# Pool-engine set-up of the value and key buffers in the attention block

A Trainium2 kernel in raw Bass, reviewed for correctness before it was run.

## The reference

~~~python
import numpy as np
import jax
import jax.numpy as jnp
def _softmax(x, axis=-1):
    return jax.nn.softmax(x, axis=axis)
def _gelu(x):
    return jax.nn.gelu(x, approximate=True)
def _silu(x):
    return jax.nn.silu(x)
def _sigmoid(x):
    return jax.nn.sigmoid(x)
def _layernorm(x, axis=-1, eps=1e-5):
    m = jnp.mean(x, axis=axis, keepdims=True)
    v = jnp.var(x, axis=axis, keepdims=True)
    return (x - m) / jnp.sqrt(v + eps)
def _scatter_add(tgt, idx, src, axis=0):
    return tgt.at[idx].add(src)
def _segment_sum(src, seg, n):
    return jax.ops.segment_sum(src, seg, n)
kernel_name = 'mk_adj_preln_d2_adj_128_7e5ce6'
def setup_inputs(seed: int = 0):
    np.random.seed(seed)
    _w = jnp.asarray
    def _rec_inputs():
        import jax
        import jax.numpy as jnp
        _gk = jax.random.key(seed)
        x = -0.000929 + 1 * jax.random.normal(jax.random.fold_in(_gk, 1), (3327, 128), jnp.float32)
        _w = (1.0 + jnp.arange(3327, dtype=jnp.float32)) ** -0.5
        _w = _w / _w.mean()
        _pij = jnp.clip(0.00120228 * _w[:, None] * _w[None, :], 0.0, 1.0)
        _a = jax.random.uniform(jax.random.fold_in(_gk, 2), (3327, 3327)) < _pij
        _a = jnp.logical_or(_a, jnp.eye(3327, dtype=bool))
        _af = _a.astype(jnp.float32)
        _af = _af * jax.random.uniform(jax.random.fold_in(_gk, 3), (3327, 3327), jnp.float32, 0.05, 1)
        adj = _af
        return x, adj
    x, adj = _rec_inputs()
    def _L0_gnn_setup():
        import jax, jax.numpy as jnp
        import numpy as np
        N = 8192
        F = 128
        key = jax.random.key(seed)
        k1, k2, k3 = jax.random.split(key, 3)
        x = jax.random.normal(k1, (N, F), dtype=jnp.float32)
        adj = jax.random.uniform(k2, (N, N), dtype=jnp.float32)
        limit = float(np.sqrt(6.0 / (F + F)))
        weight = jax.random.uniform(k3, (F, F), dtype=jnp.float32, minval=-limit, maxval=limit)
        return {'x': x, 'adj': adj, 'weight': weight}
    _L0_gnn_all = _L0_gnn_setup()
    _L0_gnn_in = {k: v for k, v in _L0_gnn_all.items() if k in ('weight', )}
    del _L0_gnn_all
    def _L1_gnn_setup():
        import jax, jax.numpy as jnp
        import numpy as np
        N = 1024
        D = 128
        H = 8
        key = jax.random.key(seed)
        ks = jax.random.split(key, 7)
        s = (D * H) ** (-0.5)
        return {'x': jax.random.normal(ks[0], (N, D), dtype=jnp.float32), 'spatial_encoding': jax.random.normal(ks[1], (N, N), dtype=jnp.float32), 'edge_encoding': jax.random.normal(ks[2], (N, N), dtype=jnp.float32), 'Wq': jax.random.normal(ks[3], (D * H, D), dtype=jnp.float32) * s, 'Wk': jax.random.normal(ks[4], (D * H, D), dtype=jnp.float32) * s, 'Wv': jax.random.normal(ks[5], (D * H, D), dtype=jnp.float32) * s, 'Wo': jax.random.normal(ks[6], (D, D * H), dtype=jnp.float32) * s}
    _L1_gnn_all = _L1_gnn_setup()
    _L1_gnn_in = {k: v for k, v in _L1_gnn_all.items() if k in ('Wq', 'Wk', 'Wv', 'Wo', )}
    del _L1_gnn_all
    return {
        "x": x,
        "adj": adj,
        "L0_gnn_weight": _L0_gnn_in["weight"],
        "L1_gnn_Wq": _L1_gnn_in["Wq"],
        "L1_gnn_Wk": _L1_gnn_in["Wk"],
        "L1_gnn_Wv": _L1_gnn_in["Wv"],
        "L1_gnn_Wo": _L1_gnn_in["Wo"],
    }
def reference(x, adj, L0_gnn_weight, L1_gnn_Wq, L1_gnn_Wk, L1_gnn_Wv, L1_gnn_Wo):
    import jax
    import jax.numpy as jnp
    def _L0_gnn_ref(x, adj, weight):
        import jax, jax.numpy as jnp
        import numpy as np
        N = 8192
        F = 128
        n = adj.shape[0]
        adj_hat = adj + jnp.eye(n, dtype=adj.dtype)
        deg = jnp.sum(adj_hat, axis=1)
        d_inv_sqrt = (deg + 1e-08) ** (-0.5)
        support = d_inv_sqrt[:, None] * adj_hat * d_inv_sqrt[None, :]
        out = jnp.matmul(jnp.matmul(support, x), weight)
        return jax.nn.relu(out)
    def _L1_gnn_ref(x, spatial_encoding, edge_encoding, Wq, Wk, Wv, Wo):
        import jax, jax.numpy as jnp
        import numpy as np
        N = 1024
        D = 128
        H = 8
        n, d = x.shape
        h = Wq.shape[0] // d
        scale = d ** (-0.5)
        q = (x @ Wq.T).reshape(d, n, h)
        k = (x @ Wk.T).reshape(d, n, h)
        v = (x @ Wv.T).reshape(d, n, h)
        a = jnp.einsum('dnh,dmh->dnm', q, k) * scale
        a = a + spatial_encoding + edge_encoding
        a = jax.nn.softmax(a, axis=2)
        out = jnp.einsum('dnm,dmh->dnh', a, v)
        out = out.reshape(n, h * d)
        return out @ Wo.T
    h = jnp.maximum(_layernorm(x, axis=-1), 0.0)
    x = x + _L0_gnn_ref(h, adj, L0_gnn_weight)
    h = jnp.maximum(_layernorm(x, axis=-1), 0.0)
    x = x + _L1_gnn_ref(h, adj, adj, L1_gnn_Wq, L1_gnn_Wk, L1_gnn_Wv, L1_gnn_Wo)
    return x
_drawn_inputs = setup_inputs
def setup_inputs(seed=0):
    import zlib
    import numpy as np
    out = dict(_drawn_inputs(seed))
    spreads = {}
    factors = {'L1_gnn_Wq': 8.0, 'L1_gnn_Wk': 8.0, 'L1_gnn_Wv': 6.345, 'L1_gnn_Wo': 8.0}
    for name, (base, spread) in spreads.items():
        noise = np.random.default_rng([zlib.crc32(name.encode()), seed]).standard_normal(out[name].shape)
        drawn = base * np.exp(spread * noise) if base else spread * noise
        out[name] = jnp.asarray(drawn.astype(out[name].dtype))
    for name, factor in factors.items():
        out[name] = (out[name] * factor).astype(out[name].dtype)
    return out
~~~

## The kernel before

This version failed with a data race:

~~~text
RaceCondition: Serialization hazard (Pool instruction with Q7 core 6 writing SBUF partitions 96-111 then Pool instruction with Q7 core 0 writing SBUF partitions 96-111): the earlier instruction is Pool instruction #117 and engine Pool is only synchronized with Pool instructions through #115 when the current instruction issues; two Q7 cores both reading, or both writing, the same 16 SBUF partitions at the same time can corrupt data and hang the Pool engine (seen on trn2 hardware). Make the Pool engine wait for the earlier instruction's completion before it issues the current one.
Earlier instruction:
I-17669 :  PL Memset out=[dt.float32@v_pad_set+152:[[6656, 128], [256, 26], [32, 4]]] mode=Const constant=1065353216  update:S[s_vz]++1
Current instruction:
I-17670 :  PL Memset out=[dt.float16@k_res_set+1277952:[[13312, 32], [3328, 4], [1, 1152]]] mode=Const constant=21504  update:S[s_kz1]++1
~~~

Parts that the change does not touch are left out, as marked.

~~~python
import concourse.bass as bass
from concourse import mybir
from contextlib import ExitStack
def graph_layers_kernel(nc, x, adj, w0, wq, wk, wv, wo, out):
    fp32 = mybir.dt.float32
    fp16 = mybir.dt.float16
    ACT = mybir.ActivationFunctionType
    ALU = mybir.AluOpType
    AX = mybir.AxisListType
    N, F = x.shape
    P = 128
    NT = (N + P - 1) // P
    NP = NT * P
    LAST = N - (NT - 1) * P
    H = wq.shape[0] // F
    HEADS = F
    GH = 8
    NG = HEADS // GH
    WB = 416
    HW = WB // 2
    NBL = NP // WB
    XC = 416
    XB = 64
    XG = 13
    LEAD = 184
    EU = 160
    XT = 4
    RB = 3
    ORDER = ("xy01v", "0xy1v", "0x1y", "x0y1v", "x01yv", "v0xy1v", "x01y", "0vxy1", "0xy1v", "0xy1V", "0xy1", "0xyV1")
    FULL = ("0xy1", "0xy1V") * 6
    HELD = 14
    FIRST = 24
    LATER = (1, 0, 1)
    AK = 12
    QR = 8
    PIECES = ((0, 9), (9, 18), (18, 26))
    KR = 52
    XR = 40
    GP = NP * P
    HALF_SCALE = float(F) ** -0.5 / 2
    MAX_STEP = 64.0
    FAR = -1.0e30
    LOW = -3.0e38
    EPS = 1e-5
    def dram(name, shape, dt):
        return nc.dram_tensor(name, shape, dt)
# ... lines 47 to 80 left out
    with top:
        gate[0] = top.enter_context(nc.semaphore("s_gate"))
        def open_(ctx):
            return (lambda n, s, d: ctx.enter_context(nc.sbuf_tensor(n, s, d)),
                    lambda n, s, d: ctx.enter_context(nc.psum_tensor(n, s, d)),
                    lambda n: ctx.enter_context(nc.semaphore(n)))
        with ExitStack() as shared:
# ... lines 88 to 96 left out
            X = [pb(f"X{i}", [P, 2, 512], fp32) for i in range(2)]
# ... lines 98 to 108 left out
            OFF = (0, 3, 6)
            SPAN = 3 * NBL * NT * 4
            END = NBL * NT * 4
            def max_bias(sp, x, gi):
                c, t = gi // 2, gi % 2
                r0 = x * 256 + t * P
                n = min(P, N - r0)
                src = adj[r0:r0 + n, c * 2 * XC:(c + 1) * 2 * XC] if c < 3 else adj_tail[r0:r0 + n, :]
                sp.dma_start(adj_row[gi % 4][0:n], src).then_inc(s_ar[gi % 4], 16)
            def max_queries(sp, g, x, buf):
# ... lines 119 to 201 left out
            with ExitStack() as c1:
# ... lines 203 to 279 left out
                GROUPS = [(4 * i, min(4, NT - 4 * i)) for i in range((NT + 3) // 4)]
                GN = len(GROUPS)
# ... lines 282 to 295 left out
                with nc.Block() as block:
                    @block.sync
                    def _(sp):
                        def load(t, second):
                            s, r0 = slot(t), t * P
                            if t == NT - 1:
                                sp.dma_start(row[s][0:112, 0:N], adj[r0:r0 + 112, :]).then_inc(s_ll, 16)
                                sp.dma_start(row[s][112:LAST, 0:N], adj[r0 + 112:N, :]).then_inc(s_ll, 16)
                            else:
                                sp.dma_start(row[s][:, 0:N], adj[r0:r0 + P, :]).then_inc(s_ld[s], 16)
                        sp.sem_inc(s_st, 64)
                        sp.sem_inc(s_mx, 64 * 24)
# ... lines 308 to 310 left out
                        for i in range(NT):
# ... lines 312 to 316 left out
                            if i == RB - 1:
                                sp.dma_start(w0s[:], w0[:, :]).then_inc(s_in, 16)
                                for j, rows in enumerate((wq.rearrange("(b h) f -> b h f", h=H), wk.rearrange("(b h) f -> b h f", h=H),
                                                          wv.rearrange("(j p) f -> p j f", p=P))):
                                    sp.dma_start(wst[:, j, :, :], rows).then_inc(s_w, 16)
# ... lines 322 to 606 left out
                                        pe.wait_ge(s_ev[n % 2], n // 2)
                                    g0, m = GROUPS[g]
                                    for i in range(m):
                                        last = nc.tensor.transpose(tr[n % 2][:, i * P:(i + 1) * P], row[slot(t)][:, (g0 + i) * P:(g0 + i + 1) * P], ident[:])
                                    last.then_inc(s_trp[n % 2], 1)
                                if t >= 1 and g >= 4:
                                    project(t, g - 4, 0)
                                for u in units_at(t, g):
                                    maximum(pe, 0, u, 1, END * NG)
                                    maximum(pe, 0, u, 0, END * NG)
                                if g == 0 and t >= 1:
                                    products(t - 1, GN - 1)
                                elif g and t < NT:
                                    products(t, g - 1)
                                if t >= 1 and g == 1:
                                    pe.wait_ge(s_agc, t)
                                    if t >= 2:
                                        pe.wait_ge(s_vc, 2 * t - 2)
                                    nc.tensor.matmul(upd, aggs[(t - 1) % 2][:], w0s[:], start=True, stop=True).then_inc(s_u, 1)
                                if t >= 1 and g == 3:
                                    pe.wait_ge(s_h2, t)
                                    nc.tensor.transpose(hTp, h2[:], ident[:]).then_inc(s_ht, 1)
                                if t >= 1 and g >= 4:
                                    project(t, g - 4, 1)
            with ExitStack() as c4:
                sb, pb, sem = open_(c4)
                k_res = sb("k_res", [P, GH // 2, NP], fp16)
                q_blk = [sb(f"q_blk{i}", [P, GH // 2, WB], fp16) for i in range(2)]
                adj_key = [sb(f"adj_key{i}", [P, WB], fp32) for i in range(AK)]
                v_pad = sb("v_pad", [P, NT, GH, 32], fp32)
                prob = [sb(f"prob{i}", [P, 4, WB], fp32) for i in range(QR)]
                o_sb = [sb(f"o_sb{i}", [P, WB], fp32) for i in range(2)]
                O = pb("O", [P, 512], fp32)
                S = [pb(f"S{i}", [P, 512], fp32) for i in range(3)]
                s_set = sem("s_set")
                s_vz = sem("s_vz")
                s_kz = [sem(f"s_kz{i}") for i in range(2)]
                s_z = sem("s_z")
                s_s = [sem(f"s_s{i}") for i in range(3)]
                s_e = [sem(f"s_e{i}") for i in range(3)]
                s_b = [sem(f"s_b{i}") for i in range(3)]
                s_ak = [sem(f"s_ak{i}") for i in range(AK)]
                s_pv = sem("s_pv")
                s_oc = sem("s_oc")
                s_os = [sem(f"s_os{i}") for i in range(2)]
                s_kr = [sem(f"s_kr{i}") for i in range(len(PIECES))]
                s_v = [sem(f"s_v{i}") for i in range(len(PIECES))]
                s_qp = [sem(f"s_qp{i}") for i in range(2)]
                def fill_of(j, d):
                    b = j % 3
                    return 8 * (j - b) + 3 * (OFF[b] + d) + b
                def job_of(f):
                    i = f // 3 - OFF[f % 3]
                    return (3 * (i // 8) + f % 3, i % 8) if i >= 0 else (-1, 0)
                in_block = [sorted(((fill_of(NT * n + s, 4 * q + 3), s, q) for s in range(NT) for q in range(2))) for n in range(3)]
                at_rank = [[(s, q) for _, s, q in rows] for rows in in_block]
                rank_at = [{sq: r for r, sq in enumerate(rows)} for rows in at_rank]
                def quad_of(rank):
                    n = rank // (2 * NT)
                    s, q = at_rank[n % 3][rank % (2 * NT)]
                    return NT * n + s, q
                def rank_of(j, q):
                    n = j // NT
                    return 2 * NT * n + rank_at[n % 3][(j % NT, q)]
                BORN = {(0, 0): 0, (2, 1): 7, (1, 0): 2, (0, 1): 3, (2, 0): 4, (1, 1): 5}
                BACK = {0: (0, 0, 0), 1: (2, 1, -1), 2: (1, 0, 0), 3: (0, 1, 0), 4: (2, 0, 0), 5: (1, 1, 0)}
                def born(j, q):
                    return 6 * (j // 3) + BORN[(j % 3, q)]
                def born_at(c):
                    b, q, back = BACK[c % 6]
                    return 3 * (c // 6 + back) + b, q
                def place(h):
                    cycle, i = (h + HELD) // 12, (h + HELD) % 12
                    fills = done = 0
                    for letter in "".join(ORDER):
                        fills += letter in "01"
                        done += " vV".index(letter) if letter in "vV" else 0
                        if done > i:
                            return 24 * cycle + fills
                    return 24 * cycle + 24
                AFTER = HELD + 2
                LATE = FIRST + 4
                def maxima_needed(n):
                    return XG * (n // NBL) + -(-((n % NBL + 1) * WB) // (2 * P))
                def spans(eng, first, last, body):
                    with eng.Fori(0, NG // 3) as k:
                        body(k, first, first + SPAN, 4 * SPAN)
                    body(NG // 3, first, last, END)
                def group_values(eng, g, piece):
                    r0, r1 = PIECES[piece]
                    for c in range(2):
                        for d in range(4):
                            eng.dma_start(v_pad[:, r0:r1, 4 * c + d, 16 * c:16 * c + H],
                                         v_heads[:, r0:r1, ds(g * GH + (4 * c + d), 1), :].rearrange("p t d h -> p (t d) h")).then_inc(s_v[piece], 16)
                with nc.Block() as block:
                    @block.sync
                    def _(sp):
                        def group_keys(g, piece):
                            r0, r1 = PIECES[piece]
                            cols = slice(r0 * P, r1 * P)
                            for rg in range(2):
                                base = 64 * rg
                                sp.dma_start(k_res[base:base + 16, :, cols], k_pairs[0:16, ds(g * 4, 4), rg, cols]).then_inc(s_kr[piece], 16)
                                sp.dma_start(k_res[base + 16:base + 24, :, cols], k_pairs[0:8, ds(g * 4, 4), rg, cols]).then_inc(s_kr[piece], 16)
                                n = 3 + rg
                                sp.dma_start(k_res[base + 24:base + 40, 4 - n:4, cols], k_pairs[0:16, ds(g * 4, n), 1 - rg, cols]).then_inc(s_kr[piece], 16)
                                sp.dma_start(k_res[base + 40:base + 48, 4 - n:4, cols], k_pairs[0:8, ds(g * 4, n), 1 - rg, cols]).then_inc(s_kr[piece], 16)
                        def queries(g, bl, par):
                            cols = slice(bl * WB, (bl + 1) * WB)
                            for rg in range(2):
                                base = 64 * rg
                                sp.dma_start(q_blk[par][base:base + 8, :, :], q_pairs[0:8, ds(g * 4, 4), rg, cols]).then_inc(s_qp[par], 16)
                                sp.dma_start(q_blk[par][base + 8:base + 24, :, :], q_pairs[0:16, ds(g * 4, 4), rg, cols]).then_inc(s_qp[par], 16)
                                n = 3 + rg
                                sp.dma_start(q_blk[par][base + 24:base + 32, 4 - n:4, :], q_pairs[16:24, ds(g * 4, n), 1 - rg, cols]).then_inc(s_qp[par], 16)
                                sp.dma_start(q_blk[par][base + 32:base + 48, 4 - n:4, :], q_pairs[16:32, ds(g * 4, n), 1 - rg, cols]).then_inc(s_qp[par], 16)
                        def keys_bias(s, bl, buf):
                            sp.dma_start(adj_key[buf][:], adjT[s * P:(s + 1) * P, bl * WB:(bl + 1) * WB]).then_inc(s_ak[buf], 16)
                        def load_maxima(third, bl, par):
                            cols = slice(bl * WB, (bl + 1) * WB)
                            for rg in range(2):
                                base = 64 * rg + 48
                                n = 3 + rg
                                sp.dma_start(q_blk[par][base:base + 2, :, :], m_pairs[third, 0:2, :, rg, cols]).then_inc(s_mx, 16)
                                sp.dma_start(q_blk[par][base + 2:base + 4, 4 - n:4, :], m_pairs[third, 2:4, 0:n, 1 - rg, cols]).then_inc(s_mx, 16)
                        def store_out(g, bl, par):
                            n = WB if bl < NBL - 1 else WB - 1
                            for d in range(GH):
                                row = 32 * (d % 4) + 16 * (d // 4)
                                sp.dma_start(o_heads[:, ds(g * GH + d, 1), bl * WB:bl * WB + n].rearrange("r d m -> r (d m)"), o_sb[par][row:row + H + 1, 0:n]).then_inc(s_os[par], 16)
                        def tick(k, p, end):
                            u = LEAD + p
                            jobs = end // 4
                            def fills_done(j):
                                for a in (j - 2, j - 1, j):
                                    wait(sp, s_s[a % 3], k * (SPAN // 3 * 2) + (8 * (a // 3) + 8))
                            max_loads(sp, k, u, end)
                            if p >= 4 and p % 4 == 0 and p // 4 + AK - 1 < jobs:
                                j = p // 4 + AK - 1
                                wait(sp, s_b[j % 3], k * (SPAN // 12) + ((j - AK) // 3 + 1))
                                keys_bias(j % NT, j // NT % NBL, j % AK)
                            for n in range(p // 104, p // 104 + 4):
                                if n < 0 or n * NT >= jobs:
                                    continue
                                if p == 104 * (n - 1) + 12:
                                    if n >= 2:
                                        fills_done(NT * (n - 1) - 1)
                                    queries(k * 3 + n // NBL, n % NBL, n % 2)
                                if p == max(64 * maxima_needed(n) + 15 - LEAD, 104 * (n - 1) + 13):
                                    wait(sp, s_st, k * (64 * 39) + (64 * maxima_needed(n) + 64))
                                    if n >= 2:
                                        fills_done(NT * (n - 1) - 1)
                                    wait(sp, s_mx, k * (64 * 24) + (64 * n + 64 * 24))
                                    load_maxima(n // NBL % 3, n % NBL, n % 2)
                            for g in (p // END, p // END + 1):
                                if g < 1 or g * END >= end:
                                    continue
                                for piece, (r0, r1) in enumerate(PIECES):
                                    j = NT * (NBL * g - 1) + r1 - 1
                                    if p == 4 * j + 15:
                                        fills_done(j)
                                        group_keys(k * 3 + g, piece)
                                    if p == AFTER + 2 * rank_of(j, 1) + 5:
                                        wait(sp, s_pv, k * SPAN + (2 * rank_of(j, 1) + 2 + 32))
                                        group_values(sp, k * 3 + g, piece)
                            if (p - AFTER) % 104 == 2 and p > AFTER + 2:
                                n = (p - AFTER) // 104 - 1
                                wait(sp, s_oc, k * 24 + (n + 2))
                                store_out(k * 3 + n // NBL, n % NBL, n % 2)
                        for j in range(AK):
                            keys_bias(j, 0, j)
                        wait(sp, s_set, 3)
                        queries(0, 0, 0)
                        wait(sp, s_st, 64 * maxima_needed(0) + 64)
                        load_maxima(0, 0, 0)
                        for piece in range(len(PIECES)):
                            for rg in range(2):
                                wait(sp, s_kz[rg], piece + 1)
                            group_keys(0, piece)
                        for p in range(EU - LEAD, LATE):
                            tick(0, p, END * NG)
                        def body(k, first, last, end):
                            for p0 in range(first, last, 104):
                                if isinstance(k, int):
                                    for p in range(p0, min(p0 + 104, last)):
                                        tick(k, p, end)
                                else:
                                    with sp.Fori(0, 1) as z:
                                        now = sp.snap(k + z)
                                        for p in range(p0, p0 + 104):
                                            tick(now, p, end)
                        spans(sp, LATE, AFTER + END + 3, body)
                        for par in range(2):
                            wait(sp, s_os[par], 64 * NG * NBL + 128)
                    @block.gpsimd
                    def _(pool):
                        pool.memset(v_pad[:], 0.0).then_inc(s_vz, 1)
                        wait(pool, s_vz, 1)
                        pool.memset(v_pad[:, :, 0:4, 8:9], 1.0).then_inc(s_vz, 1)
                        pool.memset(v_pad[:, :, 4:8, 24:25], 1.0).then_inc(s_vz, 1)
                        for r0, r1 in PIECES:
                            pool.memset(k_res[96:P, :, r0 * P:r1 * P], MAX_STEP).then_inc(s_kz[1], 1)
                        with pool.Fori(EU // P, NG * XG // 2) as k:
                            for p in range(2):
                                max_planes(pool, 2 * k + p, p)
                    @block.scalar
                    def _(act):
                        act.sem_inc(s_oc, 1)
                        for par in range(2):
                            act.sem_inc(s_os[par], 128)
                        def bias(k, j):
                            if j >= 3:
                                act.wait_ge(s_e[j % 3], k * (SPAN // 3 * 2) + 8 * (j // 3))
                            act.wait_ge(s_ak[j % AK], k * (16 * SPAN // 4 // AK) + 16 * (j // AK + 1))
                            nc.scalar.activation(S[j % 3][:, 0:WB], adj_key[j % AK][:], ACT.Copy).then_inc(s_b[j % 3], 1)
                        def exponential(k, f, jobs):
                            j, d = job_of(f)
                            if j < 0 or j >= jobs:
                                return
                            b = j % 3
                            c = born(j, d // 4)
                            if d % 4 == 0:
                                act.wait_ge(s_pv, k * SPAN + (2 * rank_of(*born_at(c - QR)) + 2 + 32))
                            act.wait_ge(s_s[b], k * (SPAN // 3 * 2) + (8 * (j // 3) + d + 1))
                            nc.scalar.activation(prob[c % QR][:, d % 4, :], S[b][:, 0:WB], ACT.Exp, scale=2.0).then_inc(s_e[b], 1)
                        zero = mk[0][32:64, 0, 0:1].to_broadcast((32, GH // 2))
                        for r0, r1 in PIECES:
                            nc.scalar.activation(k_res[32:64, :, r0 * P:r1 * P], zero.unsqueeze(2).to_broadcast((32, GH // 2, (r1 - r0) * P)), ACT.Copy, bias=MAX_STEP).then_inc(s_kz[0], 1)
                        act.wait_ge(s_vz, 3)
                        for piece in range(len(PIECES)):
                            group_values(act, 0, piece)
                        act.wait_ge(s_z, 3)
                        for j in range(3):
                            bias(0, j)
                        def turn(k, f, jobs):
                            for late in range(2):
                                j, d = job_of(f - late)
                                if d == GH - 1 and LATER[j % 3] == late and j + 3 < jobs:
                                    bias(k, j + 3)
                        for f in range(2 * FIRST):
                            exponential(0, f, END)
                            turn(0, f, END)
                        copied = {place(104 * (n + 1) - 1): n for n in range(3 * NBL)}
                        def body(k, first, last, end):
                            for f in range(2 * first, 2 * last):
                                if f in copied:
                                    n = copied[f]
                                    act.wait_ge(s_pv, k * SPAN + (104 * (n + 1) + 32))
                                    act.wait_ge(s_os[n % 2], k * (128 * 12) + 128 * (n // 2 + 1))
                                    nc.scalar.activation(o_sb[n % 2][:], O[:, 0:WB], ACT.Copy).then_inc(s_oc, 1)
                                exponential(k, f, end // 4)
                                turn(k, f, end // 4)
                        spans(act, FIRST, FIRST + END, body)
                    @block.vector
                    def _(dve):
                        for b in range(2):
                            nc.vector.memset(q_blk[b][:], 0.0).then_inc(s_set, 1)
                        nc.vector.memset(k_res[0:32, 0:1, :], 0.0).then_inc(s_set, 1)
                        for v in range(EU, NG * XG * XB):
                            sweep(dve, v)
                        max_reduce(dve, NG * XG - 1)
                        max_turn(dve, NG * XG - 1)
                    @block.tensor
                    def _(pe):
                        pe.sem_inc(s_pv, 32)
                        pe.wait_ge(s_set, 2)
                        for b in range(3):
                            nc.tensor.matmul(S[b][:, 0:WB], q_blk[1][0:64, 0, 0:P], q_blk[1][0:64, 1, :], start=True, stop=True).then_inc(s_z, 1)
                        def scores(k, f, jobs):
                            j, d = job_of(f)
                            if j < 0 or j >= jobs:
                                return
                            b = j % 3
                            n, s = j // NT, j % NT
                            if d == 0:
                                if s == 0:
                                    pe.wait_ge(s_qp[n % 2], k * (128 * 12) + 128 * (n // 2 + 1))
                                    pe.wait_ge(s_mx, k * (64 * 24) + (64 * (n + 1) + 64 * 24))
                                if n % NBL == 0:
                                    for piece, (r0, r1) in enumerate(PIECES):
                                        if s == r0:
                                            pe.wait_ge(s_kr[piece], k * (128 * 3) + 128 * (n // NBL + 1))
                                pe.wait_ge(s_b[b], k * (SPAN // 12) + (j // 3 + 1))
                            else:
                                pe.wait_ge(s_e[b], k * (SPAN // 3 * 2) + (8 * (j // 3) + d))
                            base = 64 * (d % 2)
                            nc.tensor.matmul(S[b][:, 0:WB], k_res[base:base + KR, d // 2, s * P:(s + 1) * P], q_blk[n % 2][base:base + KR, d // 2, :],
                                             start=False, stop=True, skip_group_check=True).then_inc(s_s[b], 1)
                        def values(k, half, n_halves):
                            if half < 0:
                                return
                            rank, h = half // 2, half % 2
                            dense = n_halves == 2
                            j, q = quad_of(rank)
                            n, s = j // NT, j % NT
                            first = rank % (2 * NT) == 0 and h == 0
                            if first:
                                pe.wait_ge(s_oc, k * 24 + (n + 1))
                            if h == 0:
                                if n % NBL == 0 and q == 0:
                                    for piece, (r0, r1) in enumerate(PIECES):
                                        if s == r0:
                                            pe.wait_ge(s_v[piece], k * (128 * 3) + 128 * (n // NBL + 1))
                                pe.wait_ge(s_e[j % 3], k * (SPAN // 3 * 2) + (8 * (j // 3) + 4 * q + 4))
                            cols = slice(0, WB) if dense else slice(HW * h, HW * h + HW)
                            for d in range(4):
                                done = nc.tensor.matmul(O[32 * d:32 * d + 32, cols], v_pad[:, s, 4 * q + d, :], prob[born(j, q) % QR][:, d, cols],
                                                        start=first, stop=True, skip_group_check=True)
                            done.then_inc(s_pv, 2 if dense else 1)
                        for u in range(EU, LEAD):
                            maximum(pe, 0, u, 1, END * NG)
                            maximum(pe, 0, u, 0, END * NG)
                        def cycle(k, c, end, order):
                            half = 12 * c - HELD
                            for i, step in enumerate(order):
                                p = 12 * c + i
                                for letter in step:
                                    if letter in "01":
                                        scores(k, 2 * p + int(letter), end // 4)
                                    elif letter in "xy":
                                        maximum(pe, k, LEAD + p, 1 if letter == "x" else 0, end)
                                    else:
                                        wide = 2 if letter == "V" else 1
                                        if half < end:
                                            values(k, half, wide)
                                        half += wide
                        for c in range(FIRST // 12):
                            cycle(0, c, END * NG, ORDER)
                        def body(k, first, last, end):
                            for c in range(first // 12, last // 12):
                                cycle(k, c, end, FULL if (c - first // 12) % 26 == 1 else ORDER)
                        spans(pe, FIRST, FIRST + END + 8, body)
        with ExitStack() as c5:
            sb, pb, sem = open_(c5)
            fill = sb("fill", [H + 1, P], fp32)
            ident = sb("ident3", [P, P], fp32)
            wo_s = sb("wo_s", [F, P, H], fp32)
            wo_T = sb("wo_T", [P, H, F], fp32)
            x1s = sb("x1s", [P, NT, F], fp32)
            res = sb("res", [P, NT, F], fp32)
            oh_in = [sb(f"oh_in{i}", [P, H + 1, P], fp32) for i in range(2)]
            rec = [sb(f"rec{i}", [P, P], fp32) for i in range(2)]
            oh_T = [sb(f"oh_T{i}", [P, H, P], fp32) for i in range(2)]
            tr = [[pb(f"etr{i}{j}", [P, 512], fp32) for j in range(2)] for i in range(2)]
            pr = [pb(f"epr{i}", [P, 512], fp32) for i in range(2)]
            s_set = sem("s_eset")
            s_z = sem("s_ez")
            s_w = sem("s_ew")
            s_oh = sem("s_eoh")
            s_in = [sem(f"s_ein{i}") for i in range(2)]
            s_tr = [[sem(f"s_etr{i}{j}") for j in range(2)] for i in range(2)]
            s_tc = [[sem(f"s_etc{i}{j}") for j in range(2)] for i in range(2)]
            s_pr = [sem(f"s_epr{i}") for i in range(2)]
            s_ad = [sem(f"s_ead{i}") for i in range(2)]
            s_re = sem("s_ere")
            s_no = [sem(f"s_eno{i}") for i in range(2)]
            s_out = sem("s_eout")
            with nc.Block() as block:
                @block.sync
                def _(sp):
                    wait(sp, s_z, 1)
                    sp.dma_start(oh_t.ap()[:, N * P:GP], fill[:]).then_inc(s_oh, 16)
                    sp.dma_start(wo_s[:], wo.rearrange("f (b h) -> f b h", h=H)).then_inc(s_w, 16)
                    sp.dma_start(x1s[:], x1_rows).then_inc(s_w, 16)
                    wait(sp, s_oh, 16)
                    with sp.Fori(0, NT // 2) as k:
                        for s in range(2):
                            for j in range(2):
                                wait(sp, s_tr[s][j], k + (2 if s == 0 else 1))
                            sp.dma_start(oh_in[s][:], oh_rows[ds((2 * k + s) * P, P), :, :]).then_inc(s_in[s], 16)
                    for s in range(2):
                        wait(sp, s_ad[s], NT // 2 + 1)
                    sp.dma_start(out[0:(NT - 1) * P, :].rearrange("(t p) f -> p t f", p=P), res[:, 0:NT - 1, :]).then_inc(s_out, 16)
                    sp.dma_start(out[(NT - 1) * P:N, :], res[0:LAST, NT - 1, :]).then_inc(s_out, 16)
                    wait(sp, s_out, 32)
                @block.gpsimd
                def _(pool):
                    identity(pool, ident[:], P, s_set, s_set)
                @block.scalar
                def _(act):
                    for h in range(0, H, 4):
                        act.wait_ge(s_tr[0][h // 4], 2)
                        nc.scalar.activation(wo_T[:, h:h + 4, :], tr[0][h // 4][:].rearrange("p (a b) -> p a b", a=4), ACT.Copy).then_inc(s_tc[0][0], 1)
                    with act.Fori(0, NT // 2) as k:
                        for s in range(2):
                            act.wait_ge(s_pr[s], k + 1)
                            act.wait_ge(s_tr[s][0], k + (3 if s == 0 else 2))
                            nc.scalar.activation(oh_T[s][:, 0:4, :], tr[s][0][:].rearrange("p (a b) -> p a b", a=4), ACT.Copy).then_inc(s_tc[s][0], 1)
                @block.vector
                def _(dve):
                    nc.vector.memset(fill[:], 1.0).then_inc(s_z, 1)
                    dve.sem_inc(s_ad[0], 1)
                    dve.sem_inc(s_ad[1], 1)
                    dve.wait_ge(s_w, 32)
                    with dve.Fori(0, NT // 2) as k:
                        for s in range(2):
                            dve.wait_ge(s_in[s], 16 * k + 16)
                            nc.vector.reciprocal(rec[s][:], oh_in[s][:, H, :]).then_inc(s_re, 1)
                            dve.wait_ge(s_re, 2 * k + s + 1)
                            nc.vector.tensor_tensor(oh_in[s][:, 0:H, :], oh_in[s][:, 0:H, :], rec[s][:].unsqueeze(1).to_broadcast((P, H, P)), ALU.mult).then_inc(s_no[s], 1)
                            dve.wait_ge(s_pr[s], k + 1)
                            dve.wait_ge(s_tr[s][1], k + (3 if s == 0 else 2))
                            nc.vector.tensor_copy(oh_T[s][:, 4:8, :], tr[s][1][:].rearrange("p (a b) -> p a b", a=4)).then_inc(s_tc[s][1], 1)
# ... lines 1010 to 1038 left out
_INS = ['x', 'adj', 'L0_gnn_weight', 'L1_gnn_Wq', 'L1_gnn_Wk', 'L1_gnn_Wv', 'L1_gnn_Wo']
def kernel(**inputs):
# ... lines 1041 to 1046 left out
    for name in _INS:
        a = _np.ascontiguousarray(inputs[name])
        arrays[f"in_{name}"] = a
        args.append(nc.dram_tensor(f"in_{name}", a.shape, _mybir.dt.from_np(a.dtype), kind="ExternalInput").ap())
    n, f = inputs["x"].shape
    args.append(nc.dram_tensor("out_0", (n, f), _mybir.dt.float32, kind="ExternalOutput").ap())
# ... lines 1053 to 1056 left out
~~~

## The change

Before the attention loop, Pool zeroes `v_pad`, writes its columns of ones, and fills partitions 96 to 127 of `k_res` with `MAX_STEP` in three pieces, so that key loads can start piece by piece. The revision makes Pool wait for its own writes: first for the two fills of ones, then for each piece of `k_res`. Memsets whose Q7 cores map to partitions differently then never overlap, and the `max_planes` loop starts only after the set-up has landed.

~~~diff
--- before.py
+++ after.py
@@ -803,10 +803,12 @@
                         pool.memset(v_pad[:], 0.0).then_inc(s_vz, 1)
                         wait(pool, s_vz, 1)
                         pool.memset(v_pad[:, :, 0:4, 8:9], 1.0).then_inc(s_vz, 1)
                         pool.memset(v_pad[:, :, 4:8, 24:25], 1.0).then_inc(s_vz, 1)
-                        for r0, r1 in PIECES:
+                        wait(pool, s_vz, 3)
+                        for piece, (r0, r1) in enumerate(PIECES):
                             pool.memset(k_res[96:P, :, r0 * P:r1 * P], MAX_STEP).then_inc(s_kz[1], 1)
+                            wait(pool, s_kz[1], piece + 1)
                         with pool.Fori(EU // P, NG * XG // 2) as k:
                             for p in range(2):
                                 max_planes(pool, 2 * k + p, p)
                     @block.scalar
~~~

## The check

The check is the build for the chip, then a run in the instruction-level simulator with its race detector on. The run must end, and the outputs must be finite and agree with the reference within bounds. The ways it can end:

A. it passes
B. a data race: two accesses to the same memory (SBUF, PSUM or DRAM) that nothing orders, a PSUM bank conflict among them
C. a semaphore race: a wait that different increments can meet, or an increment or clear that is not ordered with a wait and can change what the wait sees
D. deadlock or hang: instructions wait on each other for ever, whether the build finds the cycle, the simulator stops, or the run times out
E. NaN or inf turns up in an output or on the way
F. wrong values: finite, but they differ from the reference by more than the check allows
G. a read of memory that was never written or still holds another tile's data, or an access out of bounds
H. the build refuses the kernel: no space, an operand or instruction that the hardware rules do not allow, or a check of the builder such as low-precision accumulation
I. the chip stops the program with an error

## The review, before the run

**Pool against Pool (the reported hazard).** The message shows that a memset starting at partition 96 puts core 0 on partitions 96-111. A 128-partition memset puts core 6 there. There are two such changes.
- From the `v_pad` fills to `k_res[96:P]`: `wait(pool, s_vz, 3)` now stands between them. `s_vz` gets one increment from each of three memsets, so 3 means all have completed.
- From `k_res[96:P]` to `max_planes`: the last `wait(pool, s_kz[1], piece + 1)` waits for 3, and `s_kz[1]` has exactly three increments.

The three `k_res` memsets share one mapping and are serialised anyway. The two fills of ones share the full mapping and write disjoint columns. Both follow `wait(pool, s_vz, 1)`, and the message's "through #115" shows that the detector honours this kind of wait.

**New deadlock.** Each added wait depends only on Pool memsets already issued. No other engine takes part, so no cycle is added.

**Shared semaphores.** `s_kz[1]` is also waited on by sync at `piece + 1`, and `s_vz` by scalar at 3. Waits consume nothing, and every increment comes from Pool in order.

**`k_res` writers and readers.** Vector clears `[0:32, 0:1]`, and sync waits `s_set` 3. Scalar fills 32-63 (`s_kz[0]`) and Pool fills 96-127 (`s_kz[1]`); sync waits on both before `group_keys(0, piece)`. Each piece gets 8 DMAs of 16, matching `128 * (n // NBL + 1)` in `scores`. Tensor reads rows base to base+51: 48 key rows, then four `MAX_STEP` rows. At index 0 of the lower half, rows 24-31 are zero and rows 32-47 hold 64. The matching `q_blk` rows stay zero from the memset, so the products vanish.

**`v_pad`.** Scalar's `group_values` follows `act.wait_ge(s_vz, 3)`. Sync's reloads follow `s_pv`, which follows tensor's `s_v` wait, so the increments from the two queues are ordered.

**`q_blk[1]`.** The priming matmuls read it after `s_set` 2. Sync overwrites it at p = 12. At p = 4 sync already waited for `s_b[0]` ≥ 1, which scalar raises only after `s_z` ≥ 3. That is ordered.

**PSUM.** The priming matmuls set the written bits over all of `S[b][:, 0:WB]`, so the scores, with `start=False`, add onto scalar's bias. Scores and exponentials alternate through `s_s` and `s_e`. `O` is started once per block in each quadrant. The second half-width write finds cleared bits and overwrites. `s_oc` starts at 1 and gates reuse.

**Counts per span.** 624 jobs give 208 per bank and 1664 fills, which equals `SPAN // 3 * 2`. 624/12 = 52 loads per `adj_key` buffer give 832, as written. The 24 blocks match `s_oc`, `s_mx` and the two `s_os` halves. `ORDER` and `FULL` each emit 12 halves per cycle, and every `V` falls on an even half. Block ends fall in cycles 9, 18 and 27, then repeat every 26; `FULL` runs at 3, 29 and so on, so scalar's `place` agrees with tensor.

**Space and rules.** Buffers and instructions are unchanged in kind, and the earlier version reached this block in the simulator. PSUM is eight banks: four for `X`, three for `S`, one for `O`.

**Least trust.** The earlier run stopped at the head of this block, so the long loop is unproven in this form. `max_planes`, `max_loads` and `sweep` are not shown. Scalar's `zero = mk[0][32:64, 0, 0:1]` relies on those bytes staying zero and on no load touching them. The layout suggests padding rows, but the initialising line is not visible.

Chances: A 67%, B 11%, C 4%, D 7%, E 2%, F 5%, G 2%, H 1%, I 1%.

Forecast: A

## The result

The version passed the check. It also gave the right result on a Trainium2 chip.

## Why

Two runs decide the main point. The version before stopped on a race between two Pool memsets; with waits added in that same area, the version passed. Nothing else changed except the loop header, which now yields `piece`.

**The reported pair.** The earlier instruction wrote `v_pad` at element 152 of a partition. That is 4 × 32 + 24, so it is `pool.memset(v_pad[:, :, 4:8, 24:25], 1.0)`, the second fill of ones. The current instruction wrote `k_res` from 1277952 = 96 × 13312 with 1152 columns, so it is the first piece of `k_res[96:P]`.

The two tensors are different. The conflict lies in which Q7 core serves partitions 96-111: core 6 in the 128-partition fill, core 0 in the fill that starts at 96. `wait(pool, s_vz, 3)` now stands exactly between them. Three memsets each raise `s_vz` by 1, so 3 cannot be met before the named memset has completed.

A wait for 2 would have been the small slip. The zeroing memset and the first fill of ones would meet it, and the named instruction could still be open, as in the failing run (that variant was not run).

**The three `k_res` pieces.** They cover the same partitions, 96 to 127, so each core serves the same partitions in all three. `wait(pool, s_kz[1], piece + 1)` counts 1, 2, 3 against three increments, and the last one closes the set-up before `max_planes`. A constant 1 there would have let the Pool loop start with two pieces open; whether that races depends on `max_planes`, which is left out.

The evidence does not separate the added waits. The first is tied to the message, but no run shows that the per-piece ones were needed.

**No new cycle.** Each added wait follows, in code order, the Pool memsets that raise its semaphore. None needs another engine.

**Keys over the fills.** For `rg` = 1, `group_keys` writes rows 64 to 111 and so overwrites partitions 96-111 of its piece. `wait(sp, s_kz[rg], piece + 1)` holds those DMAs until that piece is filled. Later memsets touch other columns, so they may run beside the DMAs. Rows 112-115 keep `MAX_STEP` for the last four of the `KR` = 52 rows.

**Values over the ones.** `act.wait_ge(s_vz, 3)` precedes the first `group_values`. Those DMAs write columns 0-7 and 16-23 with `H` = 8, so the ones at 8 and 24 survive every reload. A destination one column wider would have destroyed them.

**The seeded scores.** Scalar writes the bias to `S` and the matmuls add with `start=False`. The Trainium skill's "PSUM — Partial Sum Buffer" says Scalar and Vector writes leave the written bits alone and that a matmul adds only where the bit is set. The three priming matmuls set the bits over `0:WB`, and `act.wait_ge(s_z, 3)` keeps the bias behind them. Without the priming, the result would hang on bits left by earlier matmuls.

**The long loop.** The failing run did not vouch for it. The increments per span agree with the waits (1664 fills per bank, 832 per `adj_key` semaphore), and this pass is the evidence that the rest holds. The line that initialises `mk` is left out, so why `zero` is zero remains open.

## On a chip

A simulator pass leaves open how the Q7 cores drift apart under real timing; the tool message itself says that this overlap has corrupted data and hung the Pool engine on trn2 hardware. This version also gave the right result on a Trainium2 chip, which agrees with the added ordering but, as a result on a chip without stated repetitions, does not explore every timing. This rests on the tool message and the added waits.

## The review in hindsight

The forecast was right. The step that decided it was "From the `v_pad` fills to `k_res[96:P]`: `wait(pool, s_vz, 3)` now stands between them", together with the count of three increments and the remark that each wait depends only on Pool memsets already issued.

One statement went further than the printed code: "There are two such changes" treats the step into `max_planes` as a proven change of mapping, though that function's body is left out. The waits place `max_planes` behind the set-up memsets either way, so the forecast did not depend on it.

The doubt kept for the long loop was fair, since the earlier run had stopped before it. The doubt about `mk` was fair as well, and the printed code does not resolve it; no fault showed there.

## What to carry to other kernels

When Pool instructions with no wait between them start at different partitions, work out which Q7 core serves each group of 16 partitions. Two instructions on different tensors can still conflict if different cores serve the same partitions, so put a wait between them. Count the increments and wait for the value that is reached only when every earlier conflicting instruction has completed; a lower value can leave the hazard open. Check also whether the new wait depends on anything besides instructions that the same engine issued before it, since a wait on another engine's work may close a cycle.
